# A change to a kernel

A Trainium2 kernel in Tile for eight cores. Each change is traced through the code before it is run; then its result is given, and at the end why.

## The inputs

From the reference program:

~~~python
kernel_name = 'mk_early_fusion_d1_tok_img1024_r4_9fe0ab'
~~~

The reference program's inputs, by name, type and shape, before any split over the cores:

~~~text
x: bfloat16 [64, 3, 224, 224]
txt: bfloat16 [64, 32, 256]
L0_tok_W_embed: bfloat16 [768, 256]
L0_tok_b_embed: bfloat16 [256]
L0_tok_pos_embed: bfloat16 [1, 196, 256]
L0_attn_Wq: bfloat16 [256, 256]
L0_attn_Wk: bfloat16 [256, 256]
L0_attn_Wv: bfloat16 [256, 256]
L0_attn_Wo: bfloat16 [256, 256]
L0_attn_bo: bfloat16 [256]
L0_ffn_w_up: bfloat16 [1024, 256]
L0_ffn_w_down: bfloat16 [256, 1024]
~~~

## The kernel

This version passes the check below.

~~~python
import concourse.bass as bass
import concourse.tile as tile
from concourse import mybir
from concourse.libnrt import PhysicalAddress, logical_to_physical_core_id
from concourse.masks import make_identity
from concourse.replica_groups import get_dma_mask_from_physical
F32 = mybir.dt.float32
BF16 = mybir.dt.bfloat16
ACT = mybir.ActivationFunctionType
ALU = mybir.AluOpType
AX = mybir.AxisListType
ET = mybir.EngineType
NB = 8
S = 228
NI = 196
T0, T1 = 128, 100
TSZ = (T0, T1)
D = 256
H = 16
FF = 1024
LN_EPS = 1e-5
RMS_EPS = 1e-8
SHIFT = -46.0
RL_MIN, RL_MAX = 1e-33, 1e33
DMA_T = {"q": (4, 5, 6), "c": (1, 2, 3, 4), "f": (1, 2, 3)}
ALL8 = ("core_a", "core_b", "hbm")
def input_shard_spec():
    return {
        "x": (ALL8, None, None, None),
        "txt": (ALL8, None, None),
    }
ORDER = (
    "r2 a0 a0 a0 a0 a0 b0 r2 r3 b0 a1 r3 b0 a1 b0 a1 "
    "a1 a1 s0 b0 a2 a2 b1 s0 b1 a2 a2 b1 b1 a2 b2 s0 "
    "b1 a3 s0 v0 d0 b2 m0 s1 a3 b0 d0 b2 a4 s1 a3 e0 "
    "b1 a3 a4 b2 s1 u0 v0 a4 d1 a3 e0 s1 b3 b2 m1 e0 "
    "a4 s2 v0 a4 e0 a5 a5 a6 s2 b2 b3 u0 b4 a5 b3 v0 "
    "b3 s2 a6 u0 b4 d1 s2 s3 a5 e1 e0 b4 a7 u0 a5 b3 "
    "b3 s3 d2 b5 b4 a7 s3 a6 a6 b5 s3 d2 e0 a6 a7 s4 "
    "e2 e1 a7 d3 b4 u0 b4 b6 m2 a7 s4 b5 b6 b5 v0 d3 "
    "s4 s4 s5 m3 b7 b5 e2 d4 b5 e1 b6 s5 d4 b7 b6 s5 "
    "e2 e3 e3 e1 e3 e4 d5 e2 s5 b6 s6 e1 e1 b7 s6 b7 "
    "b6 d5 e3 e4 e4 s6 e5 b7 d6 e4 e2 f0 f0 e2 e5 b7 "
    "e3 e3 f1 s6 f1 h0 e4 h0 c0 h0 s7 d6 e5 e4 h1 e6 "
    "s7 h1 s7 e6 s7 d7 f2 f2 d7 h1 e5 g0 f3 f3 e7 e5 "
    "h2 e6 h2 f4 e7 h2 e5 e6 h3 e6 f4 h3 g0 h3 e7 e6 "
    "g0 f5 e7 h4 f5 e7 h4 f6 e7 f6 h5 h4 h5 h5 f7 f7 "
    "h6 h6 h6 h7 h7 h7 "
)
def kernel(tc, ins, outs):
    nc = tc.nc
    x, txt = ins["x"], ins["txt"]
    out = outs[0]
    with (
        tc.sbuf_pool(name="const", bufs=1) as cp,
        tc.sbuf_pool(name="keep", bufs=1) as kp,
        tc.sbuf_pool(name="work", bufs=2) as wp,
        tc.psum_pool(name="ps_s", bufs=2) as ps_s,
        tc.psum_pool(name="ps_m", bufs=3) as ps_m,
        tc.psum_pool(name="ps_v", bufs=1) as ps_v,
    ):
        xs4 = [kp.tile([128, 8 * 2 * D], BF16, name=f"xt{i}") for i in range(4)]
        xv = [t[:, 0:14 * 224].rearrange("p (i w) -> p i w", i=14) for t in xs4]
        xs = [xv[b % 4] for b in range(NB)]
        we = cp.tile([128, 8, D], BF16, name="we")
        warm = cp.tile([128, 512], BF16, name="warm")
        nc.vector.memset(warm[:], 0.0)
        nc.vector.memset(we[96:128], 0.0)
        nc.vector.memset(xs4[0][96:128], 0.0)
        for i in range(1, 4):
            for p in (32, 64):
                nc.vector.memset(xv[i][p:p + 32, :, 216:224], 0.0)
        def x_part(eng, b, c, sh):
            src = x[b, c].rearrange("(i p) w -> p i w", p=16)
            if sh == 0:
                eng.dma_start(out=xs[b][c * 16:(c + 1) * 16, :, :], in_=src)
            else:
                eng.dma_start(out=xs[b][48 + c * 16:48 + (c + 1) * 16, :, 0:216], in_=src[:, :, 8:224])
        def load_x(b):
            for c in range(3):
                for sh in range(2):
                    x_part(nc.sync, b, c, sh)
        h = kp.tile([128, NB, 2, D], BF16, name="h")
        nc.vector.memset(h[64:128, :, 1, :], 0.0)
        nc.vector.memset(xs4[1][96:128], 0.0)
        wsrc = ins["L0_tok_W_embed"].rearrange("(cp s o) e -> s cp o e", s=2, o=8)
        nc.scalar.dma_start(out=we[0:48], in_=wsrc[0])
        x_part(nc.sync, 0, 0, 0)
        x_part(nc.gpsimd, 0, 0, 1)
        nc.scalar.dma_start(out=we[48:96], in_=wsrc[1])
        x_part(nc.sync, 0, 1, 0)
        x_part(nc.gpsimd, 0, 1, 1)
        x_part(nc.scalar, 0, 2, 0)
        x_part(nc.sync, 0, 2, 1)
        wT = [cp.tile([128, 2, D], BF16, name="wT" + nm) for nm in "qkvo"]
        wqT, wkT, wvT, woT = wT
        def load_w(i):
            nm = ("L0_attn_Wq", "L0_attn_Wk", "L0_attn_Wv", "L0_attn_Wo")[i]
            nc.sync.dma_start_transpose(out=wT[i][:], in_=ins[nm][:, :])
        load_w(0)
        load_w(1)
        posb = cp.tile([128, 2, D], BF16, name="posb")
        pos = ins["L0_tok_pos_embed"]
        bb = cp.tile([128, D], BF16, name="bb")
        bo = cp.tile([128, D], BF16, name="bo")
        nc.sync.dma_start(out=posb[:, 0, :], in_=pos[0, 0:128, :])
        nc.sync.dma_start(out=posb[0:68, 1, :], in_=pos[0, 128:196, :])
        nc.sync.dma_start(out=bb[:], in_=ins["L0_tok_b_embed"][:].unsqueeze(0).to_broadcast([128, D]))
        nc.sync.dma_start(out=h[68:100, :, 1, :], in_=txt.rearrange("b t d -> t b d"))
        load_x(1)
        load_w(2)
        load_w(3)
        nc.sync.dma_start(out=bo[:], in_=ins["L0_attn_bo"][:].unsqueeze(0).to_broadcast([128, D]))
        load_x(2)
        load_x(3)
        wu_raw = wp.tile([128, 2, FF], BF16, name="wu_raw", tag="hg", bufs=3)
        nc.sync.dma_start_transpose(out=wu_raw[:], in_=ins["L0_ffn_w_up"][:, :])
        wd_raw = wp.tile([128, 8, D], BF16, name="wd_raw", tag="wd", bufs=1)
        nc.sync.dma_start_transpose(out=wd_raw[:], in_=ins["L0_ffn_w_down"][:, :])
        pw = ps_m.tile([128, 512], F32, name="mm")
        for _ in range(18):
            nc.tensor.matmul(pw[:], warm[:, 0:128], warm[:], start=True, stop=True)
        ident = cp.tile([128, 128], BF16, name="ident")
        make_identity(nc, ident[:])
        ones_f = cp.tile([128, 128], F32, name="ones_f")
        nc.vector.memset(ones_f[:], 1.0)
        ones_b = cp.tile([128, 1], BF16, name="ones_b")
        nc.vector.memset(ones_b[:], 1.0)
        me = cp.tile([128, 2], F32, name="me")
        for par in range(2):
            nc.vector.tensor_reduce(out=me[:, par:par + 1], in_=ident[:].rearrange("p (a b c) -> p a b c", b=2, c=16)[:, :, par, :], axis=AX.XY, op=ALU.add)
        nhalf = cp.tile([128, 4], F32, name="nhalf")
        nc.vector.memset(nhalf[:], -0.5)
        phalf = cp.tile([128, 4], F32, name="phalf")
        nc.vector.memset(phalf[:], 0.5)
        vaug, p0s, p1s, hqs, kTs = [], [], [], [], []
        for i in range(2):
            k = kp.tile([128, 2, 256], BF16, name=f"kT{i}")
            nc.vector.memset(k[:, :, S:256], 0.0)
            kTs.append(k)
            v = kp.tile([128, 2, H, 32], BF16, name=f"vaug{i}")
            nc.gpsimd.memset(v[:, :, :, 16:32], 1.0)
            vaug.append(v)
            p = kp.tile([128, 2, 4, 2, 256], BF16, name=f"p0_{i}")
            nc.gpsimd.memset(p[:].rearrange("p c a r q -> p (c a r) q")[:, :, S:256], 1.0)
            p0s.append(p)
            p = kp.tile([128, 4, 4, 128], BF16, name=f"p1_{i}")
            nc.gpsimd.memset(p[:].rearrange("p a e q -> p (a e) q")[:, :, T1:128], 1.0)
            p1s.append(p)
            p = kp.tile([128, 8, 256], BF16, name=f"hq{i}")
            nc.gpsimd.memset(p[:, :, S:256], 1.0)
            hqs.append(p)
        ys = [kp.tile([128, 2, D], BF16, name=f"y{i}") for i in range(3)]
        for y in ys:
            nc.gpsimd.memset(y[96:128, 1, :], 0.0)
        rl = kp.tile([128, NB, 2, H], F32, name="rl")
        flag = kp.tile([128, 16], BF16, name="flag")
        flags = kp.tile([128, 8, 16], BF16, name="flags")
        nc.vector.tensor_tensor(out=posb[:, 0, :], in0=posb[:, 0, :], in1=bb[:], op=ALU.add)
        nc.vector.tensor_tensor(out=posb[0:68, 1, :], in0=posb[0:68, 1, :], in1=bb[0:68, :], op=ALU.add)
        nc.scalar.preload_act_table_set("exp_and_others")
        wuT = cp.tile([128, 2, FF], BF16, name="wuT")
        wdT = cp.tile([128, 8, D], BF16, name="wdT")
        def ternary(raw, wt, nm, tag, bufs):
            yield
            red = cp.tile([128, 1], F32, name=nm + "red")
            junk = wp.tile(list(raw.shape), BF16, name=nm + "abs", tag=tag, bufs=bufs)
            nc.scalar.activation(out=junk[:], in_=raw[:], func=ACT.Abs, accum_out=red[:])
            yield
            ps = ps_m.tile([128, 1], F32, name="mm")
            nc.tensor.matmul(ps[:], ones_f[:], red[:], start=True, stop=True)
            thr = cp.tile([128, 2], F32, name=nm + "thr")
            k = 0.5 / (D * FF)
            nc.vector.tensor_scalar(out=thr[:, 0:1], in0=ps[:], scalar1=k, scalar2=None, op0=ALU.mult)
            nc.vector.tensor_scalar(out=thr[:, 1:2], in0=ps[:], scalar1=-k, scalar2=None, op0=ALU.mult)
            yield
            a = wp.tile(list(raw.shape), BF16, name=nm + "a", tag=tag, bufs=bufs)
            nc.vector.tensor_scalar(out=a[:], in0=raw[:], scalar1=thr[:, 0:1], scalar2=None, op0=ALU.is_gt)
            yield
            nc.vector.tensor_scalar(out=raw[:], in0=raw[:], scalar1=thr[:, 1:2], scalar2=None, op0=ALU.is_lt)
            yield
            nc.vector.tensor_tensor(out=wt[:], in0=a[:], in1=raw[:], op=ALU.subtract)
        def stats(src, mv):
            for t in range(2):
                bs = wp.tile([128, 6], F32, name="bs", bufs=4)
                nc.vector.bn_stats(out=bs[:], in_=src[:, t, :])
                nc.vector.bn_aggr(out=mv[:, t, :], in_=bs[:])
        def normalize(src, mv, sc, xn):
            for t in range(2):
                nc.vector.tensor_scalar(out=xn[:, :, t, :], in0=src[:, t, :].rearrange("p (c d) -> p c d", c=2), scalar1=mv[:, t, 0:1], scalar2=sc[:, t:t + 1], op0=ALU.subtract, op1=ALU.mult)
        def transpose_tok(xn, dst, width, by_dma=False):
            if by_dma:
                nc.sync.dma_start_transpose(out=dst[:].rearrange("p c (t k) -> p (c t) k", k=128), in_=xn[:].rearrange("p c t d -> p (c t d)"))
                return
            pt = ps_m.tile([128, 2, 256], BF16, name="mm")
            for t in range(2):
                n = min(128, width - t * 128)
                for dc in range(2):
                    nc.tensor.transpose(pt[:, dc, t * 128:t * 128 + n], xn[:n, dc, t, :], ident[:n, :n])
            nc.vector.tensor_copy(out=dst[:, :, 0:width], in_=pt[:, :, 0:width])
        st1 = {}
        def stage_a(b, preload=True):
            yield
            hT = wp.tile([128, 2, NI], BF16, name="hT")
            for ec in range(2):
                ps = ps_m.tile([128, NI], F32, name="mm")
                for o in range(8):
                    rhs = xs[b].rearrange("p i (j o) -> p i j o", o=16)[:, :, :, o]
                    nc.tensor.matmul(ps[:].rearrange("p (i j) -> p i j", i=14), we[:, o, ec * 128:(ec + 1) * 128], rhs, start=(o == 0), stop=(o == 7))
                nc.scalar.copy(out=hT[:, ec, :], in_=ps[:])
                if b == 0 and ec == 1:
                    for p in (32, 64):
                        nc.gpsimd.memset(xv[0][p:p + 32, :, 216:224], 0.0)
                if preload and ec == 1 and b + 4 < NB:
                    load_x(b + 4)
                yield
            pt = ps_m.tile([128, 2, D], BF16, name="mm")
            for tt, n in ((0, 128), (1, 68)):
                for ec in range(2):
                    nc.tensor.transpose(pt[:n, tt, ec * 128:(ec + 1) * 128], hT[:, ec, tt * 128:tt * 128 + n], ident[:])
            for tt, n in ((0, 128), (1, 68)):
                nc.vector.tensor_tensor(out=h[:n, b, tt, :], in0=pt[:n, tt, :], in1=posb[:n, tt, :], op=ALU.add)
            yield
            mv = wp.tile([128, 2, 2], F32, name="mv", bufs=3)
            stats(h[:, b], mv)
            yield
            ve = wp.tile([128, 2], F32, name="ve", bufs=3)
            sc = wp.tile([128, 2], F32, name="sc", bufs=3)
            nc.gpsimd.tensor_scalar(out=ve[:], in0=mv[:, :, 1], scalar1=1.0, scalar2=LN_EPS, op0=ALU.mult, op1=ALU.add)
            nc.gpsimd.tensor_tensor(out=sc[:], in0=ve[:], in1=nhalf[:, 0:2], op=ALU.pow)
            st1[b] = (mv, sc)
        qkv = {}
        def stage_b(b, fast=True):
            yield
            mv, sc = st1[b]
            xn = wp.tile([128, 2, 2, 128], BF16, name="xn", bufs=3)
            normalize(h[:, b], mv, sc, xn)
            yield
            xT = wp.tile([128, 2, 256], BF16, name="xT")
            transpose_tok(xn, xT, 256, b in DMA_T["q"] and fast)
            yield
            qe = wp.tile([128, 2, S], BF16, name="qe")
            qo = wp.tile([128, 2, S], BF16, name="qo")
            kT = kTs[b % 2]
            va = vaug[b % 2]
            qkv[b] = (qe, qo, kT, va)
            pq = ps_m.tile([128, 2, S], F32, name="mm")
            for oc in range(2):
                for dc in range(2):
                    nc.tensor.matmul(pq[:, oc, :], wqT[:, dc, oc * 128:(oc + 1) * 128], xT[:, dc, 0:S], start=(dc == 0), stop=(dc == 1))
            qa = wp.tile([128, 2, S], BF16, name="qa")
            nc.scalar.copy(out=qa[:], in_=pq[:])
            nc.vector.tensor_scalar(out=qe[:], in0=qa[:], scalar1=me[:, 0:1], scalar2=None, op0=ALU.mult)
            nc.vector.tensor_scalar(out=qo[:], in0=qa[:], scalar1=me[:, 1:2], scalar2=None, op0=ALU.mult)
            yield
            pk = ps_m.tile([128, 2, S], F32, name="mm")
            for oc in range(2):
                for dc in range(2):
                    nc.tensor.matmul(pk[:, oc, :], wkT[:, dc, oc * 128:(oc + 1) * 128], xT[:, dc, 0:S], start=(dc == 0), stop=(dc == 1))
            nc.scalar.copy(out=kT[:, :, 0:S], in_=pk[:])
            yield
            pv = ps_m.tile([128, 2, D], F32, name="mm")
            for tt in range(2):
                for dc in range(2):
                    nc.tensor.matmul(pv[:, tt, :], xT[:, dc, tt * 128:(tt + 1) * 128], wvT[:, dc, :], start=(dc == 0), stop=(dc == 1))
            nc.vector.tensor_copy(out=va[:, :, :, 0:16], in_=pv[:].rearrange("p t (h d) -> p t h d", d=16))
            yield
            nc.gpsimd.tensor_tensor(out=h[:, b], in0=h[:, b], in1=bo[:].unsqueeze(1).to_broadcast([128, 2, D]), op=ALU.add)
        def stage_s(b):
            yield
            qe, qo, kT, va = qkv[b]
            p0, p1 = p0s[b % 2], p1s[b % 2]
            for c in range(2):
                if c == 1:
                    yield
                sts = [ps_s.tile([128, 2, 512], F32, name="s") for _ in range(2)]
                for par, qq in ((0, qe), (1, qo)):
                    for a in range(4):
                        nc.tensor.matmul(sts[a // 2][:, a % 2, par * S:(par + 1) * S], kT[32 * a:32 * a + 32, c, 0:128], qq[32 * a:32 * a + 32, c, :], start=True, stop=True)
                for ap_ in range(2):
                    nc.scalar.activation(out=p0[:, c, ap_ * 2:ap_ * 2 + 2, :, 0:S], in_=sts[ap_][:, :, 0:2 * S].rearrange("p j (r q) -> p j r q", q=S), func=ACT.Exp, scale=0.25, bias=SHIFT)
                    dst = p0[:, c, ap_ * 2:ap_ * 2 + 2, :, 0:128].rearrange("p a r q -> p (a r) q")
                    nc.gpsimd.affine_select(out=dst, in_=dst, pattern=[[0, 4], [1, 128]], compare_op=ALU.is_ge, fill=0.0, base=0, channel_multiplier=-1)
            yield
            sts = [ps_s.tile([128, 2, 512], F32, name="s") for _ in range(2)]
            for c in range(2):
                for par, qq in ((0, qe), (1, qo)):
                    for a in range(4):
                        o = (c * 2 + par) * T1
                        nc.tensor.matmul(sts[a // 2][:, a % 2, o:o + T1], kT[32 * a:32 * a + 32, c, 128:256], qq[32 * a:32 * a + 32, c, 128:S], start=True, stop=True)
            for ap_ in range(2):
                nc.scalar.activation(out=p1[:, ap_ * 2:ap_ * 2 + 2, :, 0:T1], in_=sts[ap_][:, :, 0:4 * T1].rearrange("p j (e q) -> p j e q", q=T1), func=ACT.Exp, scale=0.25, bias=SHIFT)
            yield
            for ap_ in range(2):
                dst = p1[:, ap_ * 2:ap_ * 2 + 2, :, 0:T1].rearrange("p a e q -> p (a e) q")
                nc.gpsimd.affine_select(out=dst, in_=dst, pattern=[[0, 8], [1, T1]], compare_op=ALU.is_ge, fill=0.0, base=0, channel_multiplier=-1)
        ctxs = {}
        def stage_d(b):
            yield
            qe, qo, kT, va = qkv[b]
            p0, p1 = p0s[b % 2], p1s[b % 2]
            ctx = wp.tile([128, 2, 2, 128], BF16, name="ctx", bufs=3)
            for tt in range(2):
                if tt:
                    yield
                pc = ps_v.tile([128, H, 32], F32, name="pc")
                for hh in range(H):
                    c, a, par = hh // 8, (hh % 8) // 2, hh % 2
                    if tt == 0:
                        nc.tensor.matmul(pc[:, hh, :], p0[:, c, a, par, 0:128], va[:, 0, hh, :], start=True, stop=True)
                    else:
                        nc.tensor.matmul(pc[:, hh, :], p0[:, c, a, par, 128:256], va[:, 0, hh, :], start=True, stop=False)
                        nc.tensor.matmul(pc[:, hh, :], p1[:, a, c * 2 + par, :], va[:, 1, hh, :], start=False, stop=True)
                nc.vector.reciprocal(out=rl[:, b, tt, :], in_=pc[:, :, 16])
                nc.vector.tensor_tensor(out=ctx[:, :, tt, :].rearrange("p c (h d) -> p c h d", d=16), in0=pc[:].rearrange("p (c h) d -> p c h d", c=2)[:, :, :, 0:16], in1=rl[:, b, tt, :].rearrange("p (c h) -> p c h", c=2).unsqueeze(3).to_broadcast([128, 2, 8, 16]), op=ALU.mult)
            ctxs[b] = ctx
        ffn_in = {}
        def stage_e(b, fast=True):
            yield
            cT = wp.tile([128, 2, 256], BF16, name="cT")
            transpose_tok(ctxs[b], cT, 256, b in DMA_T["c"] and fast)
            yield
            h2 = wp.tile([128, 2, D], F32, name="h2", bufs=6)
            po = ps_m.tile([128, 2, D], F32, name="mm")
            for tt in range(2):
                for cc in range(2):
                    nc.tensor.matmul(po[:, tt, :], cT[:, cc, tt * 128:(tt + 1) * 128], woT[:, cc, :], start=(cc == 0), stop=(cc == 1))
            nc.vector.tensor_tensor(out=h2[:], in0=po[:], in1=h[:, b], op=ALU.add)
            yield
            mv = wp.tile([128, 2, 2], F32, name="mv2", bufs=3)
            stats(h2, mv)
            yield
            sv = wp.tile([128, 2, 2], F32, name="sv", bufs=2)
            sq = wp.tile([128, 2, 2], F32, name="sq", bufs=2)
            sc = wp.tile([128, 2], F32, name="sc2", bufs=3)
            nc.gpsimd.tensor_scalar(out=sv[:, 0, :], in0=mv[:, :, 1], scalar1=1.0, scalar2=LN_EPS, op0=ALU.mult, op1=ALU.add)
            nc.gpsimd.tensor_scalar(out=sv[:, 1, :], in0=mv[:, :, 1], scalar1=1.0, scalar2=0.0, op0=ALU.mult, op1=ALU.add)
            nc.gpsimd.tensor_tensor(out=sq[:], in0=sv[:], in1=phalf[:].rearrange("p (a b) -> p a b", a=2), op=ALU.pow)
            yield
            nc.vector.scalar_tensor_tensor(out=sc[:], in0=sq[:, 0, :], scalar=RMS_EPS, in1=sq[:, 1, :], op0=ALU.mult, op1=ALU.add)
            nc.vector.reciprocal(out=sc[:], in_=sc[:])
            xn = wp.tile([128, 2, 2, 128], BF16, name="xn", bufs=3)
            normalize(h2, mv, sc, xn)
            yield
            x2T = wp.tile([128, 2, 256], BF16, name="x2T", bufs=3)
            transpose_tok(xn, x2T, S, b in DMA_T["f"] and fast)
            ffn_in[b] = (x2T, h2)
        hgs = {}
        cc_at = [None, None]
        bigs = [kp.tile([128, 8 * 2 * D], BF16, name=f"big{i}") for i in range(4)]
        def stage_f(b):
            yield
            x2T, h2 = ffn_in[b]
            hg = wp.tile([128, 8, S], BF16, name="hg", tag="hg", bufs=3)
            hgs[b] = hg
            hq = hqs[b % 2]
            for fp in range(2):
                if fp:
                    yield
                pu = ps_s.tile([128, 2, 512], F32, name="s")
                for j in range(2):
                    for k in range(2):
                        f = fp * 4 + j * 2 + k
                        for dc in range(2):
                            nc.tensor.matmul(pu[:, j, k * S:(k + 1) * S], wuT[:, dc, f * 128:(f + 1) * 128], x2T[:, dc, 0:S], start=(dc == 0), stop=(dc == 1))
                g = hg[:, fp * 4:fp * 4 + 4]
                nc.scalar.activation(out=g.rearrange("p (j k) s -> p j (k s)", k=2), in_=pu[:, :, 0:2 * S], func=ACT.Gelu)
                q = hq[:, fp * 4:fp * 4 + 4, 0:S]
                if fp == 0:
                    nc.vector.tensor_tensor(out=q, in0=g, in1=g, op=ALU.mult)
                else:
                    nc.scalar.activation(out=q, in_=g, func=ACT.Square)
        def stage_h(b, send):
            yield
            x2T, h2 = ffn_in[b]
            hg, hq = hgs[b], hqs[b % 2]
            pss = ps_v.tile([128, 2], F32, name="pc")
            for tt in range(2):
                for f in range(8):
                    nc.tensor.matmul(pss[:, tt:tt + 1], hq[:, f, tt * 128:(tt + 1) * 128], ones_b[:], start=(f == 0), stop=(f == 7))
            ss = wp.tile([128, 2], F32, name="ss")
            rs = wp.tile([128, 2], F32, name="rs")
            nc.vector.tensor_scalar(out=ss[:], in0=pss[:], scalar1=1.0 / FF, scalar2=None, op0=ALU.mult)
            nc.gpsimd.tensor_tensor(out=rs[:], in0=ss[:], in1=phalf[:, 0:2], op=ALU.pow)
            yield
            y = ys[b % 3]
            pd = ps_m.tile([128, 2, D], F32, name="mm")
            for tt, n in ((0, T0), (1, T1)):
                for f in range(8):
                    nc.tensor.matmul(pd[:n, tt, :], hg[:, f, tt * 128:tt * 128 + n], wdT[:, f, :], start=(f == 0), stop=(f == 7))
            nc.vector.tensor_scalar(out=rs[:], in0=rs[:], scalar1=RMS_EPS, scalar2=None, op0=ALU.add)
            nc.vector.reciprocal(out=rs[:], in_=rs[:])
            for tt, n in ((0, T0), (1, T1)):
                nc.vector.scalar_tensor_tensor(out=y[:n, tt, :], in0=pd[:n, tt, :], scalar=rs[:n, tt:tt + 1], in1=h2[:n, tt, :], op0=ALU.mult, op1=ALU.add)
            yield
            send(b, y)
        def clear_rows(i):
            for half in range(2):
                yield
                nc.gpsimd.memset(xs4[i][96:128, half * 2048:(half + 1) * 2048], 0.0)
        def clear_tail(i):
            yield
            nc.gpsimd.memset(xs4[i][0:96, 14 * 224:], 0.0)
        def range_flag():
            yield
            ok = wp.tile([128, NB * 2 * H], F32, name="ok", bufs=1)
            cnt = wp.tile([128, 1], F32, name="cnt", bufs=1)
            rlf = rl[:].rearrange("p b t h -> p (b t h)")
            nc.vector.tensor_scalar(out=ok[:], in0=rlf, scalar1=RL_MAX, scalar2=None, op0=ALU.is_le)
            nc.vector.scalar_tensor_tensor(out=ok[:], in0=rlf, scalar=RL_MIN, in1=ok[:], op0=ALU.is_ge, op1=ALU.mult)
            nc.vector.tensor_reduce(out=cnt[:], in_=ok[:], axis=AX.X, op=ALU.add)
            yield
            tot = ps_v.tile([128, 1], F32, name="pc")
            nc.tensor.matmul(tot[:], ones_f[:], cnt[:], start=True, stop=True)
            nc.vector.tensor_scalar(out=flag[:], in0=tot[:].to_broadcast([128, 16]), scalar1=128.0 * NB * 2 * H - 0.5, scalar2=None, op0=ALU.is_ge)
            yield
            cc = cc_at[1]
            inc = cc.remote_dma_broadcast_einops(flags[:], flag[:], remote_sem=cc.sems[NB + 1], repeat="R p f -> S p R f")
            cc.wait_inc(cc.sems[NB + 1], inc, acquire=[flags[:]])
        ov = out.rearrange("(r b) s d -> b s r d", r=8)
        def everyone(cc, sem, dst, src):
            inc = cc.remote_dma_broadcast_einops(dst, src, remote_sem=sem, repeat="R p f -> S p R f")
            cc.wait_inc(sem, inc, acquire=[dst])
        def to_root(cc, parts):
            for arm in tc.SwitchCoreId([ET.Pool], n=128):
                me = arm.logical % 8
                chip = [logical_to_physical_core_id(arm.logical - me + r, arm.node_id_4) for r in range(8)]
                masks = [get_dma_mask_from_physical(p, chip[0]) for p in chip]
                root = PhysicalAddress.from_phys(chip[0])
                for sem, dst, src in parts:
                    cc.remote_dma(dst[:, me, :], src, remote_sem=sem, pid=root.pnc, routing_id=root.rid, dma_engine_mask=masks[me])
                if me == 0:
                    for sem, dst, src in parts:
                        cc.wait_inc(sem, sum(bin(m).count("1") for m in masks), acquire=[dst])
        def exchange(cc, sems, b, y, big, root_only):
            bv = big[:].rearrange("p (r t d) -> p r t d", r=8, t=2)
            if b == NB - 1 and root_only:
                to_root(cc, [(sems[tt], bv[:, :, tt, :], y[:, tt, :]) for tt in range(2)])
            elif root_only:
                to_root(cc, [(sems[0], big[:].rearrange("p (r f) -> p r f", r=8), y[:].rearrange("p t d -> p (t d)"))])
            else:
                everyone(cc, sems[0], big[:].rearrange("p (r f) -> p r f", r=8), y[:].rearrange("p t d -> p (t d)"))
            for tt, n in ((0, T0), (1, T1)):
                nc.sync.dma_start(out=ov[b, tt * 128:tt * 128 + n], in_=bv[:n, :, tt, :])
        def send(b, y):
            cc = cc_at[1]
            exchange(cc, cc.sems[b:b + 2], b, y, (bigs, xs4)[b // 4][b % 4], b >= 4)
            if b == NB - 1:
                cc_at[0].__exit__(None, None, None)
        def send_alone(b, y):
            big = bigs[b % 4]
            with tc.collective(replica_groups=[list(range(8))], shared_outs=[big[:]], sems=1) as cc:
                exchange(cc, cc.sems, b, y, big, False)
        def stage_s_true_max(b):
            yield
            qe, qo, kT, va = qkv[b]
            p0, p1 = p0s[b % 2], p1s[b % 2]
            for tt in range(2):
                n = TSZ[tt]
                for c in range(2):
                    sts = [ps_s.tile([128, 2, 512], F32, name="s") for _ in range(2)]
                    for par, qq in ((0, qe), (1, qo)):
                        for a in range(4):
                            nc.tensor.matmul(sts[a // 2][:n, a % 2, par * S:(par + 1) * S], qq[32 * a:32 * a + 32, c, tt * 128:tt * 128 + n], kT[32 * a:32 * a + 32, c, 0:S], start=True, stop=True)
                    for ap_ in range(2):
                        sf = wp.tile([128, 4, 256], F32, name="sf", tag="hg", bufs=3)
                        nc.vector.tensor_copy(out=sf[:n].rearrange("p (j r) k -> p j r k", r=2)[:, :, :, 0:S], in_=sts[ap_][:n, :, 0:2 * S].rearrange("p j (r k) -> p j r k", k=S))
                        nc.gpsimd.affine_select(out=sf[:n, :, 0:S], in_=sf[:n, :, 0:S], pattern=[[0, 4], [-1, S]], compare_op=ALU.is_ge, fill=-1e30, base=tt * 128, channel_multiplier=1)
                        nm = wp.tile([128, 4], F32, name="nm")
                        nc.vector.tensor_reduce(out=nm[:n], in_=sf[:n, :, 0:S], axis=AX.X, op=ALU.max)
                        nc.vector.tensor_scalar(out=nm[:n], in0=nm[:n], scalar1=-0.25, scalar2=None, op0=ALU.mult)
                        pb = wp.tile([128, 4, 256], BF16, name="pb", tag="wd", bufs=1)
                        nc.vector.memset(pb[:, :, S:256], 0.0)
                        for i in range(4):
                            nc.scalar.activation(out=pb[:n, i, 0:S], in_=sf[:n, i, 0:S], func=ACT.Exp, scale=0.25, bias=nm[:n, i:i + 1])
                        for kc in range(tt + 1):
                            pt = ps_m.tile([128, 4, 128], BF16, name="mm")
                            for i in range(4):
                                nc.tensor.transpose(pt[:, i, 0:n], pb[:n, i, kc * 128:(kc + 1) * 128], ident[:n, :n])
                            if kc == 0:
                                dst = p0[:, c, ap_ * 2:ap_ * 2 + 2, :, tt * 128:tt * 128 + n]
                            else:
                                dst = p1[:, ap_ * 2:ap_ * 2 + 2, c * 2:c * 2 + 2, 0:n]
                            nc.vector.tensor_copy(out=dst, in_=pt[:, :, 0:n].rearrange("p (j r) q -> p j r q", r=2))
        def true_max_pass():
            nc.vector.memset(h[64:128, :, 1, :], 0.0)
            nc.sync.dma_start(out=h[68:100, :, 1, :], in_=txt.rearrange("b t d -> t b d"))
            for b in range(NB):
                load_x(b)
                for stage in (stage_a(b, preload=False), stage_b(b, fast=False), stage_s_true_max(b), stage_d(b), stage_e(b, fast=False), stage_f(b), stage_h(b, send_alone)):
                    for _ in stage:
                        pass
        def open_exchange():
            yield
            cc_at[0] = tc.collective(replica_groups=[list(range(8))], shared_outs=[flags[:]] + [g[:] for g in (*bigs, *xs4)], sems=NB + 2)
            cc_at[1] = cc_at[0].__enter__()
        make = {
            "a": stage_a, "b": stage_b, "s": stage_s, "d": stage_d, "e": stage_e, "f": stage_f, "h": lambda b: stage_h(b, send),
            "c": lambda i: open_exchange(), "g": lambda i: range_flag(), "m": clear_tail, "r": clear_rows, "u": lambda i: ternary(wu_raw, wuT, "wu", "hg", 3), "v": lambda i: ternary(wd_raw, wdT, "wd", "wda", 1),
        }
        running = {}
        with tc.manual_schedule(engines={ET.PE, ET.Activation, ET.DVE, ET.Pool, ET.SP}):
            for step in ORDER.split():
                if step not in running:
                    running[step] = make[step[0]](int(step[1:]))
                    next(running[step])
                next(running[step], None)
        good = cp.tile([1, 1], F32, name="good")
        nc.vector.tensor_reduce(out=good[:], in_=flags[0:1, :, 0:1].rearrange("p r f -> p (r f)"), axis=AX.X, op=ALU.add)
        good_i = cp.tile([1, 1], mybir.dt.int32, name="good_i")
        nc.vector.tensor_copy(out=good_i[:], in_=good[:])
        n_good = nc.values_load(good_i[0:1, 0:1], min_val=0, max_val=8)
        with tc.If(n_good < 8):
            true_max_pass()
~~~

## The check

Each version is built for the chip and then run in the instruction-level simulator with its race detector on. The run must end, and the outputs must be finite and agree with the reference within bounds. A version can fail by a data race, a semaphore race, a deadlock, NaN or inf, wrong values, a read of memory that it has not written, or a refusal by the build. The simulator fills memory that was never written with NaN and refuses most reads of bytes that still belong to an earlier tile. Tile gives a tile its slot at its first write; tiles of one tag take their slots in the order in which the code first writes them, while other ready work may be reordered; a deadlock over slots is found when the kernel is built.

## Change 1, to the kernel above

~~~diff
--- before.py
+++ after.py
@@ -20,7 +20,7 @@
 FF = 1024
 LN_EPS = 1e-5
 RMS_EPS = 1e-8
-SHIFT = -46.0
+SHIFT = -300.0
 RL_MIN, RL_MAX = 1e-33, 1e33
 DMA_T = {"q": (4, 5, 6), "c": (1, 2, 3, 4), "f": (1, 2, 3)}
 ALL8 = ("core_a", "core_b", "hbm")
~~~

### Trace

1. The single hunk changes `SHIFT` from -46.0 to -300.0. It is used only in `stage_s`, as `bias=SHIFT` in the two Exp activations: one writes `p0[:, c, ..., 0:S]`, the other `p1[..., 0:T1]`. No shape, tag, slot, bank, semaphore or index moves. `RL_MIN, RL_MAX` stay at 1e-33 and 1e33.

2. Is the operand legal? `bias` was already a float immediate, and -300.0 is an ordinary fp32 value. The Trainium skill gives ACTIVATE as func(scale * in + bias) with immediate scale and bias. The build sees the same instructions, so space, slots and order do not change.

3. What does Exp return? The result is exp(0.25*s - 300). fp32 reaches zero, subnormals included, below an argument of about -103. Every score with 0.25*s under about 197 therefore gives 0. In the unchanged kernel the range test accepts 1/sum in [1e-33, 1e33], which means a row sum in the same range. A dominant 0.25*s - 46 is then at most about 76, so 0.25*s is at most about 122. At 122 the new argument is -178, still zero. Scores of ordinary layer-normed rows lie far below that. If the accepted range was not met before, a score above 197 would be needed, which the code gives no reason to expect.

4. First trip, b = 0, `stage_d`, tt = 0. `p0` columns 0:128 are all zero; `affine_select` only fills more zeros. The columns of `va` at 16:32 are 1.0, so `pc[:, hh, 16]` is a sum of zeros, 0. `nc.vector.reciprocal(out=rl[:, b, tt, :], in_=pc[:, :, 16])` gives inf. The next line multiplies `pc[...0:16]`, which is 0, by `rl`, inf: `ctx` is NaN. For tt = 1, queries 128:228 behave alike. The padding columns S:256 hold 1.0, so padding rows alone stay finite.

5. Does NaN run on? `ctx` goes through the transpose into `cT`, then `woT`, `h2`, `stats`, `normalize`, `stage_f`, `stage_h`, to `y`. Token rows of `y[b % 3]` are NaN: rows 0:128 at tt = 0, rows 0:100 at tt = 1. A middle trip (b = 4) and the last (b = 7) are alike.

6. Does the fallback repair this? `range_flag` compares `rlf` with RL_MAX by `is_le`; inf gives 0, so `ok` is 0, and RL_MIN's 1 times 0 keeps it 0. `cnt` counts at most the padding rows, below the threshold 128*8*2*16 - 0.5 = 32767.5. `flag` is 0 on every core, the sum is 0, and `tc.If(n_good < 8)` runs `true_max_pass()`. The bad values are detected and finite comparisons suffice.

7. Is the second pass clean of NaN? `h` rows 64:128 at t = 1 are reset and `txt` reloaded; `stage_a` rewrites the image tokens. `stage_s_true_max` rewrites `p0` and `p1` for real tokens, and `rl`, `ctx`, `h2` and `y` are rewritten. These close.

8. What about `xs4`? For b >= 4, `send` passes `(bigs, xs4)[b // 4][b % 4]`, so on core 0 `to_root` lands eight cores' `y` in `xs4[0..3]`, all 128 partitions. Rows 96:128 then hold NaN from tt = 0 tokens 96:128. In `true_max_pass`, `load_x(b)` writes rows `c * 16` to 48 and 48 to 96 only. `clear_rows` ran from ORDER's r steps, before the exchange; nothing in `true_max_pass` clears rows 96:128 again.

9. Are those rows read? `stage_a` contracts `we[:, o, ...]` with `xs[b]` over 128 partitions. `we[96:128]` is 0, which hides finite leftovers, but 0 * NaN is NaN. For b = 0, o = 0, the view's columns lie in the first 14*224 = 3136 of 4096, and each rank's block is 512 wide, so ranks 0 to 5 and part of 6 fill it. Root's `hT`, `h` and `y` become NaN. Columns 216:224 are not read, since o stops at 7 and the last j is 13, giving 215.

10. Root's NaN `y` is then broadcast by `everyone` in `send_alone` and stored to `out` for its rank. The other cores' `xs4` rows stay zero, so their own part is right.

11. Forecast: no ordering or build fault arises. inf appears in `rl` and NaN in `ctx` at the first `stage_d`, and even where a mid-run NaN is tolerated, the fallback leaves NaN in the root's output through `xs4[...][96:128]`. NaN or inf is expected.

Verdict before the run: it produces NaN or inf (chance of passing: 4 in 100).

### Result

The version produced NaN or inf.

~~~text
concourse.bass_interp.WorkerFailure: Worker process crashed during simulation: 1 (exit code 1), 2 (exit code 1), 3 (exit code 1), 4 (exit code 1), 5 (exit code 1), 6 (exit code 1), 7 (exit code 1), 8 (exit code 1)
Worker 1 raised bass_rust.NonfiniteError: rl_237 has 32768 nonfinite elements, 100%
(The other workers' errors are in this exception's `raised`, and on stderr.)
~~~

## Trying a fix

Step 4 found it: `rl_237` is `rl`, made infinite by the reciprocal of zero sums. The sums need a positive floor whose reciprocal is finite yet above `RL_MAX`, so that `range_flag` still selects the fallback.

~~~diff
--- before.py
+++ after.py
@@ -312,5 +312,6 @@
                         nc.tensor.matmul(pc[:, hh, :], p0[:, c, a, par, 128:256], va[:, 0, hh, :], start=True, stop=False)
                         nc.tensor.matmul(pc[:, hh, :], p1[:, a, c * 2 + par, :], va[:, 1, hh, :], start=False, stop=True)
-                nc.vector.reciprocal(out=rl[:, b, tt, :], in_=pc[:, :, 16])
+                nc.vector.tensor_scalar(out=rl[:, b, tt, :], in0=pc[:, :, 16], scalar1=1e-36, scalar2=None, op0=ALU.max)
+                nc.vector.reciprocal(out=rl[:, b, tt, :], in_=rl[:, b, tt, :])
                 nc.vector.tensor_tensor(out=ctx[:, :, tt, :].rearrange("p c (h d) -> p c h d", d=16), in0=pc[:].rearrange("p (c h) d -> p c h d", c=2)[:, :, :, 0:16], in1=rl[:, b, tt, :].rearrange("p (c h) -> p c h", c=2).unsqueeze(3).to_broadcast([128, 2, 8, 16]), op=ALU.mult)
             ctxs[b] = ctx
~~~

A zero sum now gives `rl` = 1e36 and `ctx` = 0, so `y` and the blocks landed in `xs4` stay finite. Since 1e36 exceeds 1e33, all cores enter `true_max_pass()`, whose sums are at least about 1 and escape the floor. No tile or semaphore is added. The remaining risk is a fault in the fallback, which the unchanged shift may never have exercised; it weighs moderately. Chance of passing: 77 in 100.

The patched version passed the check.

The run confirms that a finite reciprocal ends the fault and that the outputs agree; the patched version was not run on a chip. The patch cures it: `-300.0` stays and finite `y` reaches `xs4`. It does not win back the first pass, which the change itself made useless as a source of results: its `ctx` is now zero and must be recomputed by `true_max_pass()`. A row sum that overflows to inf could still leave NaN in `xs4[...][96:128]`; clearing those rows in `true_max_pass()` would mend that.

## Why change 1 failed

The deciding rule is the fp32 arithmetic in the code: a softmax with a constant shift needs at least one term per row that does not underflow, or its sum has no finite reciprocal. The bias of -46.0 protected these lines before: at a score of 0 the term is about 1e-20. On a chip this inf is foreseen by the fallback's `is_le` test, but the NaN it leaves in the root's `xs4[...][96:128]` would meet zero weights, which was not run.

The trace in hindsight. The forecast was right. Step 4 decided it: zero sums, then inf from the reciprocal.

Step 3 says "a score above 197 would be needed"; 0.25*s must exceed 197, so the score must exceed 788.

The failing run ended at the nonfinite `rl`, so the NaN of step 4's multiply and of steps 5 to 10 was not run. Steps 9 and 10 also rest on 0 * NaN being NaN in TensorE, which no run tested.

The second fault that the trace foresees, NaN left in root's `xs4` rows 96:128, is absent from the patched version: it takes the same fallback, but those rows hold finite `y` and `we[96:128]` is 0.

To carry over. When the constant shift of an unnormalised softmax changes, work out whether every term underflows to zero and follow the row sum into its reciprocal. A fallback that detects the bad row comes after the inf, so a checker that rejects nonfinite values stops first.
